# A change to a kernel

A Trainium2 kernel in raw Bass. Each change is traced through the code before it is run; then its result is given, and at the end why.

## The inputs

From the reference program:

~~~python
kernel_name = 'mk_prb_d2_jaxref_r4_91a37f'
~~~

The reference program's inputs, by name, type and shape:

~~~text
L0_attn_x: float32 [1, 4096, 256]
L0_attn_Wq: float32 [1024, 256]
L0_attn_Wk: float32 [1024, 256]
L0_attn_Wv: float32 [1024, 256]
L0_attn_Wo: float32 [256, 1024]
L0_attn_Wg: float32 [16, 256]
L0_attn_Wb: float32 [16, 256]
L0_attn_cq_w: float32 [1024, 1, 4]
L0_attn_cq_b: float32 [1024]
L0_attn_ck_w: float32 [1024, 1, 4]
L0_attn_ck_b: float32 [1024]
L0_attn_cv_w: float32 [1024, 1, 4]
L0_attn_cv_b: float32 [1024]
L0_ffn_router_w: float32 [16, 256]
L0_ffn_router_bias: float32 [16]
L0_ffn_up_proj: float32 [16, 256, 128]
L0_ffn_gate_proj: float32 [16, 256, 128]
L0_ffn_down_proj: float32 [16, 128, 256]
L0_ffn_sh_gate: float32 [256, 256]
L0_ffn_sh_up: float32 [256, 256]
L0_ffn_sh_down: float32 [256, 256]
L1_attn_Wq: float32 [256, 256]
L1_attn_bq: float32 [256]
L1_attn_Wk: float32 [256, 256]
L1_attn_bk: float32 [256]
L1_attn_Wv: float32 [256, 256]
L1_attn_bv: float32 [256]
L1_attn_Wo: float32 [256, 256]
L1_attn_bo: float32 [256]
L1_ffn_router_prob: float32 [4, 512, 4]
L1_ffn_norm_w: float32 [256]
L1_ffn_norm_b: float32 [256]
L1_ffn_q_w: float32 [256, 256]
L1_ffn_q_b: float32 [256]
L1_ffn_k_w: float32 [256, 256]
L1_ffn_k_b: float32 [256]
L1_ffn_v_w: float32 [256, 256]
L1_ffn_v_b: float32 [256]
L1_ffn_o_w: float32 [256, 256]
L1_ffn_o_b: float32 [256]
~~~

## The kernel

This version passes the check below. Parts that the changes do not touch are left out, as marked.

~~~python
from contextlib import ExitStack
import numpy as np
import concourse.bass as bass
from concourse import mybir
F32 = mybir.dt.float32
F16 = mybir.dt.float16
U32 = mybir.dt.uint32
ALU = mybir.AluOpType
ACT = mybir.ActivationFunctionType
AX = mybir.AxisListType
P = 128
T = 4096
D = 256
KC = D // P
NT = T // P
# ... lines 16 to 19 left out
C = 64
# ... lines 21 to 37 left out
def shape_constants():
    p = np.arange(P)
    half, s = p // C, p % C
    t = np.arange(C)
    eye = np.eye(P)
    same_head = (half[:, None] == half[None, :]).astype(float)
# ... lines 44 to 65 left out
    parts.update({
        "ones": np.ones((P, P)),
        "before": (p[:, None] < p[None, :]).astype(float),
        "tile_ends": np.tile(np.arange(NT) * P, (P, 1)).astype(float),
        "experts_up_to": (p[:, None] <= np.arange(NE)[None, :]) * (p[:, None] < NE) * 1.0,
        "slots_before": np.tile((p[:, None] < np.arange(NE)[None, :]) * (p[:, None] < NE) * float(P), (1, NT)),
        "tiles_before": np.repeat((p[:, None] < np.arange(NT)[None, :]) * (p[:, None] < NT) * 1.0, NE, 1),
# ... lines 73 to 87 left out
def wait_apart(eng, g, *waits):
    values = [eng.to_reg(value) for _, value in waits]
    eng.wait_ge(g.const_in, 16)
    for (sem, _), value in zip(waits, values):
        eng.wait_ge(sem, value)
def phase_norm_router(nc, g, ctx):
    def sb(name, shape, dt=F32):
        return ctx.enter_context(nc.sbuf_tensor(name, shape, dt))
# ... lines 96 to 98 left out
    def sem(name):
        sems.append(ctx.enter_context(nc.semaphore(name)))
        return sems[-1]
    G = BLK // P
    x_all = sb("x_all", [P, NT, D])
    stats = sb("stats", [P, G, 6])
    mean_var = sb("mean_var", [P, G, 2])
    var_eps = sb("var_eps", [P, G])
    rstd = sb("rstd", [P, G])
# ... lines 108 to 121 left out
    chosen = [sb(f"chosen{k}", [P, NT, NE]) for k in range(TOPK)]
    both = sb("both", [P, NT, NE])
    tile_sum = sb("tile_sum", [NT, NE])
    sum_before = sb("sum_before", [NT, NT, NE])
    n_tok = sb("n_tok", [NE, 1])
    above = sb("above", [NE, NT])
# ... lines 128 to 131 left out
    picked = [sb(f"picked{k}", [P, NT, NE]) for k in range(TOPK)]
    slot_f = sb("slot_f", [P, TOPK, NT])
# ... lines 134 to 152 left out
    xt_d, stage_d, kept_d, lin_d, z_d = (sem(s) for s in ("xt_d", "stage_d", "kept_d", "lin_d", "z_d"))
# ... lines 154 to 156 left out
        sem(s) for s in ("tile_sum_d", "tile_sum_s", "sum_before_d", "n_tok_d", "n_tok_s", "above_d", "n_tile_d", "n_tile_b_d"))
    last_tile_d, last_tile_s, done_by_d, owner_d, owner_s, slot_mm, picked_d, slot_d, slot_s = (
        sem(s) for s in ("last_tile_d", "last_tile_s", "done_by_d", "owner_d", "owner_s", "slot_mm", "picked_d", "slot_d", "slot_s"))
# ... lines 160 to 164 left out
    def _(sp):
# ... lines 166 to 176 left out
        sp.dma_start(late[0:NT, wide - EARLY_COLS:], g.const_d[0:NT, wide:]).then_inc(late_in, 16)
# ... lines 178 to 189 left out
    def _(dve):
# ... lines 191 to 193 left out
        def statistics(i):
            for r in range(G):
                v.bn_stats(stats[:, r, :], x_all[:, bass.ds(i * G + r, 1), :].rearrange("p a d -> p (a d)")).then_inc(stats_d, 1)
            for r in range(G):
                wait_apart(dve, g, (stats_d, i * G + (r + 1)))
                v.bn_aggr(mean_var[:, r, :], stats[:, r, :]).then_inc(mean_d, 1)
        def normalise(i):
# ... lines 201 to 203 left out
            for r in range(G):
                v.tensor_scalar(xn[:, r, :], x_all[:, bass.ds(i * G + r, 1), :].rearrange("p a d -> p (a d)"),
                                mean_var[:, r, 0:1], rstd[:, r:r + 1], ALU.subtract, ALU.mult).then_inc(xn_d, 1)
        def add_bias(i):
            dve.wait_ge(lin_d, i + 1)
            v.tensor_tensor(logits[:], p_logits[:, 0:G * WIDE].rearrange("p (r e) -> p r e", r=G)[:, :, 0:NE],
                            spread(router_b[:].unsqueeze(1), [P, G, NE]), ALU.add).then_inc(logit_d, 1)
        def route(i):
# ... lines 212 to 215 left out
            v.tensor_tensor(gap[:], top[:, :, 1], top[:, :, 0], ALU.subtract).then_inc(gap_d, 1)
# ... lines 217 to 221 left out
            v.tensor_scalar(total[:], gap_e[:], 1.0, None, ALU.add).then_inc(wt_d, 1)
# ... lines 223 to 225 left out
            v.tensor_scalar(g.weight[:, bass.ds(i * G, G), 0], share[:], 0.5, None, ALU.mult).then_inc(wt_d, 1)
            dve.wait_ge(wt_d, i * 5 + 4)
            v.tensor_tensor(g.weight[:, bass.ds(i * G, G), 1], g.weight[:, bass.ds(i * G, G), 0], gap_e[:], ALU.mult).then_inc(wt_d, 1)
# ... lines 229 to 247 left out
        dve.wait_ge(chosen_d, NT * TOPK)
        v.tensor_tensor(both[:], chosen[0][:], chosen[1][:], ALU.add).then_inc(both_d, 1)
        zg, zb = z_gates[:, :, 0:NPAIR], z_gates[:, :, NPAIR:]
        dve.wait_ge(z_d, NB)
        v.scalar_tensor_tensor(z_abs[:], zg, -1.0, zg, ALU.mult, ALU.max).then_inc(tail_v, 1)
        dve.wait_ge(tail_a, 2)
        v.scalar_tensor_tensor(log_decay[:], zg, 0.0, z_ln[:], ALU.min, ALU.subtract).then_inc(tail_v, 1)
        dve.wait_ge(tail_a, 3)
        v.tensor_scalar(b_exp[:], b_exp[:], 1.0, None, ALU.add).then_inc(tail_v, 1)
        dve.wait_ge(tail_v, 3)
        v.reciprocal(g.beta[:], b_exp[:]).then_inc(tail_v, 1)
        def slots():
            dve.wait_ge(late_in, 32)
            dve.wait_ge(tile_sum_d, 1)
            v.tensor_copy(tile_sum[:], p_logits[0:NT, 0:NE]).then_inc(tile_sum_s, 1)
            dve.wait_ge(tile_sum_s, 1)
            v.tensor_tensor(sum_before[:], late_c("tiles_before")[0:NT, :].rearrange("p (r e) -> p r e", e=NE),
                            spread(tile_sum[:].unsqueeze(1), [NT, NT, NE]), ALU.mult).then_inc(sum_before_d, 1)
# ... lines 266 to 270 left out
            v.tensor_reduce(n_tile[:], above[:], AX.X, ALU.add).then_inc(n_tile_d, 1)
            dve.wait_ge(n_tile_d, 1)
            v.tensor_scalar(n_tile_b[:], late_c("ones")[0:NE, :], n_tile[:], None, ALU.mult).then_inc(n_tile_b_d, 1)
# ... lines 274 to 278 left out
            for k in range(TOPK):
                v.tensor_tensor(picked[k][:], chosen[k][:], p_slot[:].rearrange("p (r e) -> p r e", e=NE), ALU.mult).then_inc(picked_d, 1)
            for k in range(TOPK):
                dve.wait_ge(picked_d, k + 1)
                v.tensor_reduce(slot_f[:, k, :], picked[k][:], AX.X, ALU.add).then_inc(slot_d, 1)
# ... lines 284 to 293 left out
    def _(pool):
        po = nc.gpsimd
        po.memset(g.minus_half[:], -0.5).then_inc(eps_d, 1)
        with looped(nc, pool, NB) as i:
            wait_apart(pool, g, (xn_d, i * G), (mean_d, i * G + G))
            po.tensor_scalar(var_eps[:], mean_var[:, :, 1], EPS, None, ALU.add).then_inc(eps_d, 1)
            pool.wait_ge(eps_d, i + 2)
            po.tensor_tensor(rstd[:], var_eps[:], spread(g.minus_half[:], [P, G]), ALU.pow).then_inc(rstd_d, 1)
# ... lines 302 to 305 left out
    def _(act):
        a = nc.scalar
        def stage(i):
# ... lines 309 to 322 left out
            last.then_inc(z_d, 1)
# ... lines 324 to 332 left out
        a.activation(z_exp[:], z_abs[:], ACT.Exp, scale=-1.0).then_inc(tail_a, 1)
        act.wait_ge(tail_a, 1)
        a.activation(z_ln[:], z_exp[:], ACT.Ln, bias=1.0).then_inc(tail_a, 1)
        a.activation(b_exp[:], z_gates[:, :, NPAIR:], ACT.Exp, scale=-1.0).then_inc(tail_a, 1)
    @block.tensor
    def _(pe):
# ... lines 339 to 341 left out
        def products(i):
# ... lines 343 to 349 left out
            pe.wait_ge(z_d, i)
# ... lines 351 to 355 left out
        def slots():
# ... lines 357 to 360 left out
            pe.wait_ge(z_d, NB)
            for e in range(NE):
                last = te.matmul(p_logits[0:NT, e:e + 1], both[:, :, e], ones[:, 0:1], start=True, stop=True)
# ... lines 364 to 366 left out
            te.matmul(p_gates[0:NE, 0:1], tile_sum[:], ones[0:NT, 0:1], start=True, stop=True).then_inc(n_tok_d, 1)
            pe.wait_ge(sum_before_d, 1)
            te.matmul(p_slot[:], ones[0:NT, :], sum_before[:].rearrange("p r e -> p (r e)"), start=False, stop=False)
# ... lines 370 to 385 left out
def phase_projections(nc, g, ctx):
    def sb(name, shape, dt=F32):
        return ctx.enter_context(nc.sbuf_tensor(name, shape, dt))
    sems = []
    def sem(name):
        sems.append(ctx.enter_context(nc.semaphore(name)))
        return sems[-1]
# ... lines 393 to 471 left out
    def _(act):
# ... lines 473 to 482 left out
        def logarithm(p, q):
# ... lines 484 to 486 left out
            a.activation(norm[:, q * QB:(q + 1) * QB], p_norm[q % 2][:], ACT.Ln, bias=tiny[:]).then_inc(ln_d, 1)
        def inverse_root(p, q):
            act.wait_ge(ln_d, p * QUARTERS + q + 1)
            piece = norm[:, q * QB:(q + 1) * QB]
            a.activation(piece, piece, ACT.Exp, scale=-0.5).then_inc(rec_d, 1)
        for j, n, p in groups():
            for b in range(NB):
# ... lines 494 to 502 left out
                a.activation(conv_of(n, p)[:, cols], p_proj[u % RING][:], ACT.Identity, bias=conv_b[:, n, p:p + 1], scale=conv_w[:, n, p, HALO:TAPS])
# ... lines 504 to 513 left out
    def _(dve):
        v = nc.vector
        dve.wait_ge(conv_in, 32)
        v.tensor_scalar(conv_w[:, QUERIES], conv_w[:, QUERIES], KD ** -0.5, None, ALU.mult).then_inc(scaled, 1)
        v.tensor_scalar(conv_b[:, QUERIES], conv_b[:, QUERIES], KD ** -0.5, None, ALU.mult).then_inc(scaled, 1)
        dve.wait_ge(scaled, 2)
        dve.wait_ge(cleared, 1)
        def taps(j, n, p, h):
            dve.wait_ge(raw_d, j * NB + (h + 1) * (NB // HALVES))
            rows = conv_of(n, p)[:, h * HB:(h + 1) * HB]
            for tap in range(HALO):
                if tap:
                    dve.wait_ge(tap_d, (j * HALVES + h) * (HALO - 1) + tap)
                v.scalar_tensor_tensor(rows, raw[:, j % 2, tap + h * HB:tap + (h + 1) * HB], conv_w[:, n, p, tap:tap + 1], rows,
                                       ALU.mult, ALU.add).then_inc(tap_d if tap < HALO - 1 else done_d, 1)
        def scale_keys(p, q):
            piece = conv_k[:, p % 2, q * QB:(q + 1) * QB]
            dve.wait_ge(rec_d, p * QUARTERS + q + 1)
            v.scalar_tensor_tensor(piece, norm[:, q * QB:(q + 1) * QB], 1e12, piece, ALU.min, ALU.mult).then_inc(key_d, 1)
# ... lines 533 to 542 left out
        po = nc.gpsimd
# ... lines 544 to 546 left out
def phase_delta(nc, g, ctx):
    def sb(name, shape, dt=F32):
        return ctx.enter_context(nc.sbuf_tensor(name, shape, dt))
# ... lines 550 to 552 left out
    def sem(name):
        sems.append(ctx.enter_context(nc.semaphore("d_" + name)))
        return sems[-1]
# ... lines 556 to 601 left out
    half_d, step_d, lowmm_d, lowc_d, upmm_d, up_d = (sem2(s) for s in ("half", "step", "lowmm", "lowc", "upmm", "up"))
# ... lines 603 to 611 left out
    class Couple:
        def __init__(self, eng, c, odd, uses):
# ... lines 614 to 623 left out
            self.key_loads = keep(uses * (16 * KEY_LOADS))
            self.odd, self.filled = odd, keep(uses * 16)
            self.emptied = None if self.first else keep(uses * 32 - 32)
# ... lines 627 to 684 left out
    def _(pe):
# ... lines 686 to 709 left out
        def half(n, x, k):
            freed = (rows_d[x], n.now) if k == 1 else (up_d[x], n.level[k - 1])
            wait_apart(pe, g, freed, (lowc_d[x], n.level[k]))
            each(p_pre[x], of(upper[x]), of(low_1[x] if k == 1 else inv_low[x])).then_inc(half_d[x], 1)
# ... lines 714 to 755 left out
        def one(post, pre, ahead):
# ... lines 757 to 771 left out
            if pre is not None:
                half(pre, 0, 1)
            if post is not None:
                new_state(post, 0)
            if pre is not None:
                half(pre, 1, 1)
            if post is not None:
                residual(post, 1)
            for k in range(1, NL):
                if pre is not None:
# ... lines 782 to 784 left out
                    half(pre, 0, k + 1)
                if post is not None and k <= 3:
                    (updates, outputs, new_state)[k - 1](post, 1)
                if pre is not None:
                    half(pre, 1, k + 1)
# ... lines 790 to 857 left out
    def _(dve):
# ... lines 859 to 863 left out
        def decays(n, x):
# ... lines 865 to 867 left out
            v.tensor_tensor(diff[x][:], sums[:, x], per_pair(g.cum, n.chunk[x]), ALU.subtract).then_inc(diff_d[x], 1)
# ... lines 869 to 873 left out
            v.scalar_tensor_tensor(k_g[:, r], k_t[:, r // 2, :, r % 2, :], -1.0, grow[:, r, :, 0:C], ALU.mult, ALU.mult).then_inc(kg_d[x], 1)
        def take_upper(n, x):
            dve.wait_ge(kk_d[x], n.now)
            v.tensor_tensor(low_1[x][:], p_pre[x][:], over_pairs(g.c("couples_low")), ALU.mult).then_inc(pairs_d[x], 1)
            dve.wait_ge(relb_d[x], n.now)
            v.tensor_tensor(upper[x][:], p_pre[x][:], upper[x][:], ALU.mult).then_inc(upper_d[x], 1)
        def attention(n, x):
# ... lines 881 to 885 left out
            v.tensor_tensor(qk[:, r], p_low[x][:], rel[:, r, :, 1:], ALU.mult).then_inc(att_d[x], 1)
        def take_updates(n, x):
            dve.wait_ge(udec_d, n.begun[x])
            dve.wait_ge(w_d, n.ended[x])
            v.tensor_tensor(u[:], p_b[:], per_pair(g.beta, n.chunk[x]), ALU.mult).then_inc(u_d, 1)
        def take_state(n, x):
            dve.wait_ge(sdec_d, n.ended[x])
            dve.wait_ge(new_d, n.ended[x])
            v.tensor_tensor(state[:], state_dec[:], p_b[:], ALU.add).then_inc(state_d, 1)
        def mask_step(n, x, k):
            dve.wait_ge(half_d[x], n.level[k])
            v.tensor_tensor(step[x][:], p_pre[x][:], over_pairs(masks[:, k - 1, :]), ALU.mult).then_inc(step_d[x], 1)
        def add_low(n, x, k):
            dve.wait_ge(lowmm_d[x], n.level[k + 1])
            v.tensor_tensor(inv_low[x][:], low_1[x][:], p_low[x][:], ALU.add).then_inc(lowc_d[x], 1)
        def add_up(n, x, k):
# ... lines 902 to 908 left out
            v.tensor_tensor(inv[x][:] if k < NL else inv_fin[:, n.ring[x]], inv[x][:], p_pre[x][:], ALU.add).then_inc(up_d[x], 1)
# ... lines 910 to 944 left out
    def _(pool):
        po = nc.gpsimd
# ... lines 947 to 950 left out
        def decay_state(n, x):
            pool.wait_ge(state_d, n.ended[x])
            po.tensor_tensor(state_dec[:], state[:], spread(grow[:, n.ring[x], :, C:C + 1], W), ALU.mult).then_inc(sdec_d, 1)
        def scale_rel(n, x):
            pool.wait_ge(half_d[x], n.level[0])
            pool.wait_ge(rel_d[x], n.now)
            po.tensor_tensor(upper[x][:], rel[:, n.ring[x], :, 0:C], per_pair(g.beta, n.chunk[x]), ALU.mult).then_inc(relb_d[x], 1)
        def first_inverse(n, x):
            pool.wait_ge(up_d[x], n.level[0])
            pool.wait_ge(upper_d[x], n.now)
            po.tensor_tensor(inv[x][:], upper[x][:], over_pairs(g.c("couples")), ALU.mult).then_inc(off_d[x], 1)
            pool.wait_ge(off_d[x], n.now)
            po.tensor_tensor(inv[x][:], over_pairs(g.c("eye_c")), inv[x][:], ALU.subtract).then_inc(inv1_d[x], 1)
        def first_low(n, x):
            pool.wait_ge(pairs_d[x], n.now)
            po.tensor_tensor(low_1[x][:], low_1[x][:], per_pair(beta_before, n.chunk[x]), ALU.mult).then_inc(scaled_d[x], 1)
            pool.wait_ge(scaled_d[x], n.now)
            po.tensor_tensor(low_1[x][:], over_pairs(g.c("eye_c")), low_1[x][:], ALU.add).then_inc(lowc_d[x], 1)
        def decay_updates(n, x):
            pool.wait_ge(u_d, n.ended[x])
            po.tensor_tensor(u_dec[:], u[:], spread(rel[:, n.ring[x], :, C:C + 1], W), ALU.mult).then_inc(udec_d, 1)
        def grow_queries(n, x):
# ... lines 973 to 975 left out
            po.tensor_tensor(q_t[:, r // 2, :, r % 2, :], q_t[:, r // 2, :, r % 2, :], grow[:, r, :, 1:], ALU.mult).then_inc(qg_d[x], 1)
# ... lines 977 to 1008 left out
def phase_experts(nc, g, ctx):
    def sb(name, shape, dt=F32):
        return ctx.enter_context(nc.sbuf_tensor(name, shape, dt))
    sems = []
    def sem(name):
        sems.append(ctx.enter_context(nc.semaphore("e_" + name)))
        return sems[-1]
    RING = 8
    LEAD = RING - 2
    SUB = BLK // P
# ... lines 1019 to 1036 left out
        sem(n) for n in ("xt", "xtc", "gu", "tanh", "silu", "glu", "ht", "htc", "dn", "y"))
# ... lines 1038 to 1043 left out
    def _(sp):
# ... lines 1045 to 1051 left out
        for c in range(KC):
            for half, w in ((slice(0, HID), "gate_p"), (slice(HID, 2 * HID), "up_w")):
                pieces.append((gate_up[:, c, :, half], g.given[w][:, c * P:(c + 1) * P, :].rearrange("e p h -> p e h")))
# ... lines 1055 to 1125 left out
        staged(one)
    @block.scalar
    def _(act):
        a = nc.scalar
        for b in range(NB):
            for u in range(2):
                n = 2 * b + u
                if n >= 2:
                    act.wait_ge(sglu_d, n - 1)
                act.wait_ge(sgu_d, n + 1)
                a.activation(sh_act[:, u, :], p_gate[u][:], ACT.Tanh, scale=0.5).then_inc(stanh_d, 1)
        def one(x, gu, h, dn):
            if x is not None:
                if x >= 2:
                    act.wait_ge(gu_d, x - 1)
                act.wait_ge(xt_d, x + 1)
                a.activation(x_t[:, x % 2], p_x[x % 2][:, 0:D].rearrange("p (c t) -> p c t", c=KC), ACT.Copy).then_inc(xtc_d, 1)
            if gu is not None:
                if gu >= 2:
                    act.wait_ge(glu_d, gu - 1)
                act.wait_ge(gu_d, gu + 1)
                a.activation(act_h[:, gu % 2, :], p_gu[gu % 2][:, 0:HID], ACT.Tanh, scale=0.5).then_inc(tanh_d, 1)
            if dn is not None:
                if dn >= RING:
                    act.wait_ge(y_out[dn % RING], dn // RING * 16)
                act.wait_ge(dn_d, dn + 1)
                a.activation(y[:, dn % RING, :], p_y[dn % 2][:, 0:D], ACT.Copy).then_inc(y_d, 1)
        staged(one)
    @block.vector
    def _(dve):
        v = nc.vector
        def shared_glu(n):
            b, u = divmod(n, 2)
            if b >= 2 and u == 0:
                dve.wait_ge(sout_d, (b - 1) * 2)
            dve.wait_ge(stanh_d, n + 1)
            v.scalar_tensor_tensor(sh_act[:, u, :], sh_act[:, u, :], 1.0, p_gate[u][:], ALU.add, ALU.mult).then_inc(ssilu_d, 1)
            dve.wait_ge(ssilu_d, n + 1)
            v.tensor_tensor(sh_hid[:, b % 2, u, :], sh_act[:, u, :], p_up[u][:], ALU.mult).then_inc(sglu_d, 1)
        def shared_add(b):
            for q in range(2):
                dve.wait_ge(sout_d, b * 2 + q + 1)
                kept = g.attn_tok[:, b * SUB + 2 * q:b * SUB + 2 * q + 2, :]
                v.scalar_tensor_tensor(kept, p_out[q][:].rearrange("p (s d) -> p s d", s=2), 0.5, kept, ALU.mult, ALU.add).then_inc(sadd_d, 1)
        for u in range(2):
            shared_glu(u)
        for b in range(NB):
            if b + 1 < NB:
                for u in range(2):
                    shared_glu(2 * (b + 1) + u)
            shared_add(b)
        def one(x, gu, h, dn):
            if gu is not None:
                act_n = act_h[:, gu % 2, :]
                dve.wait_ge(tanh_d, gu + 1)
                v.scalar_tensor_tensor(act_n, act_n, 1.0, p_gu[gu % 2][:, 0:HID], ALU.add, ALU.mult).then_inc(silu_d, 1)
                if gu >= 2:
                    dve.wait_ge(ht_d, gu - 1)
                dve.wait_ge(silu_d, gu + 1)
                v.tensor_tensor(hidden[:, gu % 2, :], act_n, p_gu[gu % 2][:, HID:2 * HID], ALU.mult).then_inc(glu_d, 1)
            if h is not None:
                if h >= 2:
                    dve.wait_ge(dn_d, h - 1)
                dve.wait_ge(ht_d, h + 1)
                v.tensor_copy(hid_t[:, h % 2, :], p_h[h % 2][:, 0:P]).then_inc(htc_d, 1)
        staged(one)
def phase_second_norm(nc, g, ctx):
    def sb(name, shape, dt=F32):
        return ctx.enter_context(nc.sbuf_tensor(name, shape, dt))
    def ps(name):
        return ctx.enter_context(nc.psum_tensor(name, [P, 512], F32))
    sems = []
    def sem(name):
        sems.append(ctx.enter_context(nc.semaphore("s_" + name)))
        return sems[-1]
    NQK = 2 * KC
    x_in = sb("x_tile", [P, 2, D])
    share = sb("share_tile", [P, 2, TOPK, D])
    x1 = sb("x1", [P, 2, D])
    stats = sb("s_stats", [P, 2, 2, 6])
# ... lines 1206 to 1211 stand in the diff
    xn1_t = sb("xn1_t", [P, 2, KC, P])
    z_t = sb("z_t", [P, 2, KC, P])
    kv_w = sb("kv_w", [P, KC, 2 * D])
    kv_b = sb("kv_b", [P, 2 * D])
    q_w = sb("q_w", [P, KC, D])
    q_b = sb("q_b", [P, KC])
    norm_wb = sb("norm_wb_sb", [P, KC, 2])
    norm_t = sb("norm_t", [P, 2, KC, NT])
    qk_w = sb("qk_w", [P, KC, 2 * D])
    qk_b = sb("qk_b", [P, NQK])
    v_w = sb("v_w", [P, KC, D])
    v_b = sb("v_b", [P, D])
    k_pre = sb("k_pre", [P, 2, D])
    k_min = sb("k_min", [P, 2, D])
    k_feat = sb("k_feat", [P, 2, D])
    v_ones = sb("v_ones", [P, 2, KC, P + 1])
    q_min = sb("q_min", [P, 2, KC, P])
    q_max = sb("q_max", [P, 2, KC, P])
    q_feat = sb("q_feat", [P, 2, KC, P])
    qk_f = sb("qk_f", [P, 2, NQK, P])
    qk_parts = sb("qk_parts", [P, 2, 2, NQK, P], F16)
    qk_rest = sb("qk_rest", [P, 2, NQK, P])
    zeros = sb("zeros", [P, BLK], F16)
    p_xn, p_z, p_kv, p_q, p_qk, p_v, p_sum = (
        ps(n) for n in ("ps_xn", "ps_z", "ps_kv", "ps_q", "ps_qk", "ps_v", "ps_sum"))
    w_in, ready, pad_out = sem("w_in"), sem("ready"), sem("pad_out")
# ... lines 1238 to 1245 stand in the diff
    f_d, hi_d, rest_d, lo_d, vout_d, base_d = (sem(n) for n in ("f", "hi", "rest", "lo", "vout", "base"))
    base_out = [sem(f"base_out{r}") for r in range(2)]
    q_out = [sem(f"q_out{r}") for r in range(2)]
    parts_out = [sem(f"parts_out{r}") for r in range(2)]
    LOADS = 9
    TILES = NT // EX
    READY = 2 * KC * EX + 1
    g.used_sems = sems
    class Tile:
        def __init__(self, t, r, uses):
            self.t, self.r, self.uses = t, r, uses
            self.free = max(t - 1, 0) if isinstance(t, int) else t - 1
    def steps(engine, one):
        def fixed(s):
            return Tile(s, s % 2, s // 2) if 0 <= s < NT else None
        for s in range(4):
            one(fixed(s + 1), fixed(s), fixed(s - 1), fixed(s - 2), fixed(s - 3))
        with looped(nc, engine, NT // 2 - 3) as i:
            tiles = [Tile(i * 2 + 1 + n, (n + 1) % 2, i + (n + 1) // 2) for n in range(6)]
            one(tiles[4], tiles[3], tiles[2], tiles[1], tiles[0])
            one(tiles[5], tiles[4], tiles[3], tiles[2], tiles[1])
        for s in range(NT - 2, NT + 3):
            one(fixed(s + 1), fixed(s), fixed(s - 1), fixed(s - 2), fixed(s - 3))
    block = ctx.enter_context(nc.Block())
    @block.sync
    def _(sp):
        rows = "(c p) n -> p c n"
        for dst, src in ((kv_w[:], g.given["lin_kv_t"].rearrange(rows, p=P)), (q_w[:], g.given["lin_q_t"].rearrange(rows, p=P)),
                         (qk_w[:], g.given["nest_qk_t"].rearrange(rows, p=P)), (v_w[:], g.given["nest_v_t"].rearrange(rows, p=P)),
                         (kv_b[:], g.given["lin_kv_b"].partition_broadcast(P)), (v_b[:], g.given["nest_v_b"].partition_broadcast(P)),
                         (q_b[:], g.given["lin_q_b"][:, :]), (qk_b[:], g.given["nest_qk_b"][:, :]), (norm_wb[:], g.given["norm_wb"][:, :, :])):
            sp.dma_start(dst, src).then_inc(w_in, 16)
        sp.wait_ge(cleared, 3)
        for n in (0, 1, NQK, NQK + 1):
            sp.dma_start(g.parts_d[n, :, T:], zeros[:]).then_inc(pad_out, 16)
        def load(n):
            sp.wait_ge(half_d, n.free)
            sp.dma_start(x_in[:, n.r, :], g.given["x"][bass.ds(n.t * P, P), :]).then_inc(x_d[n.r], 16)
        def one(ahead, a, b, c, d):
            if ahead is not None:
                load(ahead)
            if b is not None:
                wait_apart(sp, g, (base_d, b.t + 1))
                sp.dma_start(g.base_d[bass.ds(b.t * P, P), :], base[:, b.r, :]).then_inc(base_out[b.r], 16)
            if d is not None:
                wait_apart(sp, g, (qf_d, d.t + 1))
                sp.dma_start(g.lin_q_d[:, :, bass.ds(d.t * P, P)].rearrange("c p t -> p c t"), q_feat[:, d.r]).then_inc(q_out[d.r], 16)
                wait_apart(sp, g, (lo_d, d.t + 1))
                sp.dma_start(g.parts_d[:, :, bass.ds(d.t * P, P)].rearrange("n p t -> p n t"),
                             qk_parts[:, d.r].rearrange("p s n t -> p (s n) t")).then_inc(parts_out[d.r], 16)
        load(Tile(0, 0, 0))
        steps(sp, one)
        sp.wait_ge(pad_out, 64)
        for r in range(2):
            sp.wait_ge(base_out[r], 16 * NT // 2)
            sp.wait_ge(q_out[r], 16 * NT // 2)
            sp.wait_ge(parts_out[r], 16 * NT // 2)
    @block.gpsimd
    def _(pool):
        po = nc.gpsimd
        po.memset(zeros[:], 0.0).then_inc(cleared, 1)
        po.memset(v_ones[:], 1.0).then_inc(cleared, 1)
        po.memset(g.v_one[:], 1.0).then_inc(cleared, 1)
        def fetch(t):
            r = t % 2
            if t >= 2:
                pool.wait_ge(x1_d, t - 1)
            for k in range(TOPK):
# ... lines 1314 to 1351 stand in the diff
        pe.wait_ge(w_in, 16 * LOADS)
        def turn(b):
            t, r = b.t, b.r
            pe.wait_ge(xns_d, t)
            pe.wait_ge(xn1_d, t + 1)
            for c in range(KC):
                last = te.transpose(p_xn[:, c * P:(c + 1) * P], xn1[:, r, c * P:(c + 1) * P], g.c("eye"))
            last.then_inc(xnt_d, 1)
            pe.wait_ge(zs_d, t)
            pe.wait_ge(z_d, t + 1)
            for c in range(KC):
                last = te.transpose(p_z[:, c * P:(c + 1) * P], z[:, r, c * P:(c + 1) * P], g.c("eye"))
            last.then_inc(zt_d, 1)
        def linear(n):
            t, r = n.t, n.r
            pe.wait_ge(vone_d, t)
            pe.wait_ge(kpre_d, t)
            pe.wait_ge(xns_d, t + 1)
            for c in range(KC):
                last = te.matmul(p_kv[:], xn1_t[:, r, c, :], kv_w[:, c, :], start=c == 0, stop=c == KC - 1)
            last.then_inc(kv_d, 1)
            pe.wait_ge(qmax_d, t * KC)
            for m in range(KC):
                for c in range(KC):
                    last = te.matmul(p_q[:, m * P:(m + 1) * P], q_w[:, c, m * P:(m + 1) * P], xn1_t[:, r, c, :], start=c == 0, stop=c == KC - 1)
            last.then_inc(q_d, 1)
        def nested_values(n):
            t, r = n.t, n.r
            pe.wait_ge(vout_d, t)
            pe.wait_ge(zs_d, t + 1)
            for c in range(KC):
                last = te.matmul(p_v[:, 0:D], z_t[:, r, c, :], v_w[:, c, :], start=c == 0, stop=c == KC - 1)
            last.then_inc(v_d, 1)
        def nested_queries_keys(n):
            t, r = n.t, n.r
            pe.wait_ge(f_d, t)
            for m in range(NQK):
                for c in range(KC):
                    last = te.matmul(p_qk[:, m * P:(m + 1) * P], qk_w[:, c, m * P:(m + 1) * P], z_t[:, r, c, :], start=c == 0, stop=c == KC - 1)
            last.then_inc(qk_d, 1)
        def sums(d):
            t, r = d.t, d.r
            pe.wait_ge(acc_d, t + 1)
            pe.wait_ge(kf_d, t + 1)
            for c in range(KC):
                last = te.matmul(p_sum[:, c * (P + 1):(c + 1) * (P + 1)], k_feat[:, r, c * P:(c + 1) * P], v_ones[:, r, c, :], start=True, stop=True)
            last.then_inc(sum_d, 1)
        def one(ahead, a, b, c, d):
            if d is not None:
                sums(d)
            if c is not None:
                linear(c)
                nested_values(c)
            if b is not None:
                turn(b)
            if c is not None:
                nested_queries_keys(c)
        steps(pe, one)
    @block.scalar
    def _(act):
        a_ = nc.scalar
        act.wait_ge(ready, READY)
        def key_exp(n):
            act.wait_ge(kmin_d, n.t + 1)
            a_.activation(k_min[:, n.r, :], k_min[:, n.r, :], ACT.Exp).then_inc(kexp_d, 1)
# ... lines 1417 to 1422 stand in the diff
            act.wait_ge(xnt_d, t + 1)
            a_.activation(xn1_t[:, r], p_xn[:, 0:D].rearrange("p (c t) -> p c t", c=KC), ACT.Copy).then_inc(xns_d, 1)
            wait_apart(act, g, (qk_d, b.free), (zt_d, t + 1))
            for c in range(KC):
                last = a_.activation(z_t[:, r, c, :], p_z[:, c * P:(c + 1) * P], ACT.Identity,
                                     bias=norm_t[:, 1, c, bass.ds(t, 1)], scale=norm_t[:, 0, c, bass.ds(t, 1)])
            last.then_inc(zs_d, 1)
        def high(n):
            t, r = n.t, n.r
            act.wait_ge(rest_d, n.free)
            act.wait_ge(qk_d, t + 1)
            for m in range(NQK):
                last = a_.activation(qk_f[:, r, m, :], p_qk[:, m * P:(m + 1) * P], ACT.Identity, bias=qk_b[:, m:m + 1], scale=QK_SCALE)
            last.then_inc(f_d, 1)
            act.wait_ge(parts_out[r], n.uses * 16)
            act.wait_ge(f_d, t + 1)
            a_.activation(qk_parts[:, r, 0], qk_f[:, r], ACT.Copy).then_inc(hi_d, 1)
        def low(d):
# ... lines 1441 to 1446 stand in the diff
                low(d)
            if c is not None:
# ... lines 1449 to 1454 stand in the diff
    @block.vector
    def _(dve):
        v = nc.vector
        dve.wait_ge(w_in, 16 * LOADS)
        dve.wait_ge(cleared, 3)
        keep = g.c("keep").rearrange("p (c e) -> p c e", c=KC)
        for n in range(2):
            for c in range(KC):
                for e in range(EX):
                    v.tensor_scalar(norm_t[:, n, c, e * TILES:(e + 1) * TILES], spread(keep[:, c, e:e + 1], [P, TILES]),
                                    norm_wb[:, c, n:n + 1], None, ALU.mult).then_inc(ready, 1)
        v.tensor_scalar(qk_b[:], qk_b[:], QK_SCALE, None, ALU.mult).then_inc(ready, 1)
        v.memset(g.kv_sum[:], 0.0).then_inc(acc_d, 1)
        def residual(a):
            t, r = a.t, a.r
            dve.wait_ge(x_d[r], a.uses * 16 + 16)
            dve.wait_ge(base_d, a.free)
            v.tensor_tensor(x1[:, r, :], x_in[:, r, :], g.attn_tok[:, bass.ds(t, 1), :].rearrange("p a d -> p (a d)"), ALU.add).then_inc(half_d, 1)
            dve.wait_ge(routed_in[r], a.uses * 32 + 32)
            for k, (done, ready) in enumerate(((half_d, routed_d), (routed_d, x1_d))):
                dve.wait_ge(done, t + 1)
                v.scalar_tensor_tensor(x1[:, r, :], share[:, r, k, :], g.weight[:, bass.ds(t, 1), k], x1[:, r, :], ALU.mult, ALU.add).then_inc(ready, 1)
            wait_apart(dve, g, (x1_d, t + 1))
            v.bn_stats(stats[:, r, 0, :], x1[:, r, :]).then_inc(st1_d, 1)
            wait_apart(dve, g, (st1_d, t + 1))
# ... lines 1480 to 1497 stand in the diff
            dve.wait_ge(kf_d, n.free)
            dve.wait_ge(kv_d, t + 1)
            v.tensor_tensor(k_pre[:, r, :], p_kv[:, 0:D], kv_b[:, 0:D], ALU.add).then_inc(kpre_d, 1)
            v.tensor_tensor(v_ones[:, r, :, 0:P], p_kv[:, D:].rearrange("p (c t) -> p c t", c=KC),
                            kv_b[:, D:].rearrange("p (c t) -> p c t", c=KC), ALU.add).then_inc(vone_d, 1)
            dve.wait_ge(kpre_d, t + 1)
            v.tensor_scalar(k_min[:, r, :], k_pre[:, r, :], 0.0, None, ALU.min).then_inc(kmin_d, 1)
        def queries(n):
            t, r = n.t, n.r
            dve.wait_ge(qf_d, n.free)
            dve.wait_ge(q_d, t + 1)
            for c in range(KC):
                v.tensor_scalar(q_min[:, r, c, :], p_q[:, c * P:(c + 1) * P], q_b[:, c:c + 1], 0.0, ALU.add, ALU.min).then_inc(qmin_d, 1)
# ... lines 1511 to 1516 stand in the diff
            v.tensor_tensor(g.v_one[:, bass.ds(t, 1), :, 0:3:2, :].rearrange("p a n h d -> p (a n) h d"),
                            p_v[:, 0:D].rearrange("p (n h d) -> p n h d", h=2, d=DF), v_b[:].rearrange("p (n h d) -> p n h d", h=2, d=DF),
                            ALU.add).then_inc(vout_d, 1)
        def sums(d):
            t = d.t
            dve.wait_ge(acc_d, t + 1)
            dve.wait_ge(sum_d, t + 1)
            v.tensor_tensor(g.kv_sum[:].rearrange("p c n -> p (c n)"), g.kv_sum[:].rearrange("p c n -> p (c n)"),
                            p_sum[:, 0:KC * (P + 1)], ALU.add).then_inc(acc_d, 1)
        def one(ahead, a, b, c, d):
            if a is not None:
                residual(a)
            if d is not None:
                sums(d)
            if c is not None:
                keys_values(c)
            if a is not None:
                normed(a)
# ... lines 1535 to 1543 stand in the diff
        return ctx.enter_context(nc.sbuf_tensor(name, shape, dt))
    sems = []
    def sem(name):
        sems.append(ctx.enter_context(nc.semaphore("a_" + name)))
        return sems[-1]
    HP = HF // 2
    NKT = T // P
    KB = T // BLK
    SUB = BLK // P
    ROW = 3 * DF
    KR = ROW + 1
    VW = 2 * DF
    HALF = P // 2
    NUM = (slice(0, DF), slice(3 * DF, P))
    DEN = (slice(DF, 2 * DF), slice(2 * DF, 3 * DF))
    NMAX = 2 * SUB * KB
    MAX_END = NKT - 3
    EARLY = NMAX - 2 * MAX_END
    ROW_AT = (ROW, ROW - DF)
    PIECES = 8
    PW = BLK // PIECES
    MAX_ROW = 2.0 ** 15
    FINAL_AT = (20, 22, 24, 26)
    DENS_AT, DENR_AT = (1, 4), 2 * PIECES + 1
    NUMS_AT = (3, 7)
    keys = sb("keys", [P, HF, T], F16)
    queries = sb("queries", [P, HP, 2, BLK], F16)
    eye_h = sb("eye_h", [P, P], F16)
    prob = sb("prob", [P, 2, 2, BLK])
    part_max = sb("part_max", [P, 2 * SUB, KB])
    row_max = sb("row_max", [P, 2 * SUB])
    neg_max = sb("neg_max", [P, 2 * SUB], F16)
    o_raw = sb("o_raw", [P, BLK])
    o_inv = sb("o_inv", [P, BLK])
    o_num = sb("o_num", [P, BLK])
    attn = sb("attn", [P, KC, BLK])
    lin_q = sb("lin_q", [P, KC, BLK])
    kv_block = sb("kv_block", [P, KC, P])
    ks_block = sb("ks_block", [P, KC, P])
    den = sb("den", [P, KC, BLK])
    lin = sb("lin", [P, KC, BLK])
    lin_o = sb("lin_o", [P, KC, D])
    nest_o = sb("nest_o", [P, KC, D])
    nest_ob = sb("nest_ob", [P, KC, NB, D])
    bias = sb("bias", [P, D])
    nest_b = sb("nest_b", [P, D])
    bias_b = sb("bias_b", [P, NB, D])
    base = sb("base_block", [P, SUB, D])
    out = sb("out_tile", [P, SUB, D])
    p_s = [ctx.enter_context(nc.psum_tensor(f"p_s{n}", [P, 2, BLK], F32)) for n in range(2)]
    p_m = [ctx.enter_context(nc.psum_tensor(f"p_m{n}", [P, BLK], F32)) for n in range(2)]
    p_o = ctx.enter_context(nc.psum_tensor("p_o", [P, BLK], F32))
    p_f = ctx.enter_context(nc.psum_tensor("p_f", [P, BLK], F32))
    w_in, cleared, ready = sem("w_in"), sem("cleared"), sem("ready")
    keys_in = [sem(f"keys_in{n}") for n in range(HP)]
    q_in = [sem(f"q_in{n}") for n in range(HP)]
    s_d, exp_d, pv_d, mm_d, red_d, max_d, neg_d, row_d, rowc_d = (
        sem(n) for n in ("s", "exp", "pv", "mm", "red", "max", "neg", "row", "rowc"))
    o_d, num_d, inv_d, attn_d = sem("o"), sem("num"), sem("inv"), sem("attn")
    lq_in, base_in, dens_d, dene_d, denr_d, nums_d, lin_d, fin_d, bb_d, out_d, out_out = (
        sem(n) for n in ("lq_in", "base_in", "dens", "dene", "denr", "nums", "lin", "fin", "bb", "out", "out_out"))
    LOADS = 6
    READY = 3 * NB + sum(D >> (b * EX // NB) < D for b in range(NB)) + 2 * KC
    g.used_sems = sems
    def place(h):
        return h // (HF // KC), (h % (HF // KC)) * DF
    def blocks(engine, one):
        one(0, None)
        with looped(nc, engine, NB - 1) as i:
            one(i + 1, i)
    def max_steps(j):
        start = EARLY + 2 * j if j < MAX_END else 2 * (j - MAX_END)
        return range(start, start + 2)
    def max_step(k):
        hh, rest = divmod(k, NMAX // 2)
        return (hh,) + divmod(rest, KB)
    block = ctx.enter_context(nc.Block())
    @block.sync
    def _(sp):
        def load_queries(b, p):
# ... lines 1624 to 1628 left out
        for p in range(HP):
# ... lines 1630 to 1634 left out
            if p == 0:
                for dst, src in ((lin_o[:], g.given["lin_o_t"].rearrange("(c p) n -> p c n", p=P)),
                                 (nest_o[:], g.given["nest_o_t"].rearrange("(c p) n -> p c n", p=P)),
                                 (bias[:], g.given["lin_o_b"].partition_broadcast(P)), (nest_b[:], g.given["nest_o_b"].partition_broadcast(P))):
# ... lines 1639 to 1642 left out
        def one(b, before):
            sp.wait_ge(nums_d, b * KC)
            sp.dma_start(lin_q[:], g.lin_q_d[:, :, bass.ds(b * BLK, BLK)].rearrange("c p t -> p c t")).then_inc(lq_in, 16)
            for p in range(HP):
                sp.wait_ge(s_d, (b * HP + p + 1) * NKT)
                load_queries(b + 1, p)
                if p == 0:
# ... lines 1650 to 1652 left out
                    sp.dma_start(base[:], g.base_d[bass.ds(b * BLK, BLK), :].rearrange("(s p) d -> p s d", p=P)).then_inc(base_in, 16)
# ... lines 1654 to 1657 left out
    def _(pool):
        po = nc.gpsimd
# ... lines 1660 to 1666 left out
        for b in range(NB):
            e = b * EX // NB
            m = D >> e
            for c in range(KC):
                po.tensor_scalar(nest_ob[:, c, b, 0:m], nest_o[:, c, 0:m], keep[:, c, e:e + 1], None, ALU.mult).then_inc(ready, 1)
            po.tensor_tensor(bias_b[:, b, 0:m], bias[:, 0:m], nest_b[:, 0:m], ALU.add).then_inc(ready, 1)
            if m < D:
                po.tensor_copy(bias_b[:, b, m:], bias[:, m:]).then_inc(ready, 1)
        for c in range(KC):
            po.tensor_tensor(kv_block[:, c, :], g.kv_sum[:, c, 0:P], g.c("head_block"), ALU.mult).then_inc(ready, 1)
            po.tensor_scalar(ks_block[:, c, :], g.c("head_block"), g.kv_sum[:, c, P:], None, ALU.mult).then_inc(ready, 1)
        pool.wait_ge(ready, READY)
        def normalise(n, p):
            for hh in range(2):
# ... lines 1681 to 1684 left out
                po.tensor_tensor(attn[at:at + DF, c, :], o_num[DEN[hh], :], o_inv[DEN[hh], :], ALU.mult).then_inc(attn_d, 1)
        def one(b, before):
            for p in range(HP):
                if p == 0:
# ... lines 1689 to 1692 left out
                    po.tensor_tensor(base[:], base[:], spread(bias_b[:, bass.ds(b, 1), :], [P, SUB, D]), ALU.add).then_inc(bb_d, 1)
# ... lines 1694 to 1804 left out
    def _(act):
# ... lines 1806 to 1816 left out
        def one(b, before):
            for p in range(HP):
                n = b * HP + p
                for j in range(NKT):
                    act.wait_ge(pv_d, n * NKT + (j - 1) if before is not None or p > 0 or j > 0 else 0)
                    act.wait_ge(s_d, n * NKT + (j + 1))
                    a.activation(prob[:, j % 2], p_s[j % 2][:], ACT.Exp, scale=SCORE_SCALE).then_inc(exp_d, 1)
# ... lines 1824 to 1832 left out
    def _(dve):
# ... lines 1834 to 1838 left out
        def max_end(n):
# ... lines 1840 to 1843 left out
            v.tensor_scalar(neg_max[:], row_max[:], -1.0 / MAX_ROW, None, ALU.mult).then_inc(neg_d, 1)
# ... lines 1845 to 1851 left out
        def add_base(b, s):
            if s == 0:
                dve.wait_ge(bb_d, b + 1)
                dve.wait_ge(out_out, b * 16)
            dve.wait_ge(fin_d, b * SUB + (s + 1))
            v.tensor_tensor(out[:, s, :], p_f[:, 0:D], base[:, s, :], ALU.add).then_inc(out_d, 1)
# ... lines 1858 to 1862 left out
        def one(b, before):
            for p in range(HP):
# ... lines 1865 to 1871 left out
                for j in range(NKT):
# ... lines 1873 to 1880 left out
                    if p == 0 and before is not None and j - 1 in FINAL_AT:
                        add_base(before, FINAL_AT.index(j - 1))
                    if p == 1 and j - 1 in DENS_AT:
# ... lines 1884 to 1887 left out
                        v.tensor_scalar(den[:, c, :], p_f[:], 1e-6, None, ALU.add).then_inc(dene_d, 1)
# ... lines 1889 to 1893 left out
                    if p == 3 and j - 1 in NUMS_AT:
# ... lines 1895 to 1899 left out
                        v.tensor_tensor(lin[:, c, :], p_f[:], den[:, c, :], ALU.mult).then_inc(lin_d, 1)
# ... lines 1901 to 1905 left out
        for s in range(SUB):
            add_base(NB - 1, s)
# ... lines 1908 to 1916 left out
def build(nc, shapes):
# ... lines 1918 to 1928 left out
    g.base_d = nc.dram_tensor("base_d", (T, D), F32, kind="Internal").ap()
    with ExitStack() as whole:
        def sb(name, shape, dt=F32):
            return whole.enter_context(nc.sbuf_tensor(name, shape, dt))
# ... lines 1933 to 1939 left out
        g.slot = sb("slot", [P, NT, TOPK], U32)
        g.weight = sb("weight", [P, NT, TOPK])
# ... lines 1942 to 1946 left out
        with ExitStack() as until_sum:
# ... lines 1948 to 1962 left out
            g.attn_tok = until_norm.enter_context(nc.sbuf_tensor("attn_tok", [P, NT, D], F32, side="right"))
# ... lines 1964 to 1969 left out
        g.v_one = sb("v_one", [P, NT, HF // 2, 3, DF])
# ... lines 1971 to 2014 left out
~~~

## The check

Each version is built for the chip and then run in the instruction-level simulator with its race detector on. The run must end, and the outputs must be finite and agree with the reference within bounds. A version can fail by a data race, a semaphore race, a deadlock, NaN or inf, wrong values, a read of memory that it has not written, or a refusal by the build. The simulator fills memory that was never written with NaN and refuses most reads of bytes that still belong to an earlier tile.

## Change 1, to the kernel above

~~~diff
--- before.py
+++ after.py
@@ -1206,6 +1206,7 @@
     mean_var = sb("s_mean_var", [P, 2, 2, 2])
     var_eps = sb("s_var_eps", [P, 2, 2])
     rstd = sb("s_rstd", [P, 2, 2])
+    shift = sb("s_shift", [P, 2, 2])
     xn1 = sb("xn1", [P, 2, D])
     base = sb("base", [P, 2, D])
     z = sb("z", [P, 2, D])
@@ -1238,8 +1239,8 @@
     cleared = sem("cleared")
     x_d = [sem(f"x_in{r}") for r in range(2)]
     routed_in = [sem(f"routed_in{r}") for r in range(2)]
-    half_d, routed_d, x1_d, st1_d, mv1_d, ve1_d, rs1_d, xn1_d, st2_d, mv2_d, ve2_d, rs2_d, z_d = (
-        sem(n) for n in ("half", "routed", "x1", "st1", "mv1", "ve1", "rs1", "xn1", "st2", "mv2", "ve2", "rs2", "z"))
+    half_d, routed_d, x1_d, st1_d, mv1_d, ve1_d, rs1_d, sh1_d, xn1_d, st2_d, mv2_d, ve2_d, rs2_d, sh2_d, z_d = (
+        sem(n) for n in ("half", "routed", "x1", "st1", "mv1", "ve1", "rs1", "sh1", "xn1", "st2", "mv2", "ve2", "rs2", "sh2", "z"))
     xnt_d, xns_d, zt_d, zs_d, kv_d, q_d, qk_d, v_d = (sem(n) for n in ("xnt", "xns", "zt", "zs", "kv", "q", "qk", "v"))
     kpre_d, vone_d, kmin_d, kexp_d, kf_d, sum_d, acc_d, qmin_d, qmax_d, qexp_d, qf_d = (
         sem(n) for n in ("kpre", "vone", "kmin", "kexp", "kf", "sum", "acc", "qmin", "qmax", "qexp", "qf"))
@@ -1314,38 +1315,28 @@
                 po.indirect_dma_start(share[:, r, k, :], None, g.y_d[:, :], bass.IndirectOffsetOnAxis(ap=g.slot[:, t, k:k + 1], axis=0)
                                       ).then_inc(routed_in[r], 16)
         fetch(0)
-        def root(a, n, mv_d, ve_d, rs_d, used_d):
+        def root(a, n, mv_d, ve_d, rs_d, sh_d, used_d):
             r = a.r
             wait_apart(pool, g, (used_d, a.free), (mv_d, a.t + 1))
             po.tensor_scalar(var_eps[:, r, n:n + 1], mean_var[:, r, n, 1:2], EPS, None, ALU.add).then_inc(ve_d, 1)
             pool.wait_ge(ve_d, a.t + 1)
             po.tensor_tensor(rstd[:, r, n:n + 1], var_eps[:, r, n:n + 1], g.minus_half[:], ALU.pow).then_inc(rs_d, 1)
-        def add_base(a):
-            pool.wait_ge(base_out[a.r], a.uses * 16)
-            pool.wait_ge(xn1_d, a.t + 1)
-            po.tensor_tensor(base[:, a.r, :], x1[:, a.r, :], xn1[:, a.r, :], ALU.add).then_inc(base_d, 1)
-        def query_features(c):
-            pool.wait_ge(q_out[c.r], c.uses * 16)
-            pool.wait_ge(qmax_d, c.t * KC + KC)
-            pool.wait_ge(qexp_d, c.t + 1)
-            po.tensor_tensor(q_feat[:, c.r], q_max[:, c.r], q_min[:, c.r], ALU.add).then_inc(qf_d, 1)
+            pool.wait_ge(rs_d, a.t + 1)
+            po.tensor_scalar(shift[:, r, n:n + 1], mean_var[:, r, n, 0:1], rstd[:, r, n:n + 1], -1.0, ALU.mult, ALU.mult).then_inc(sh_d, 1)
         def remainders(d):
             pool.wait_ge(lo_d, d.free)
             pool.wait_ge(hi_d, d.t + 1)
             po.tensor_tensor(qk_rest[:, d.r], qk_f[:, d.r], qk_parts[:, d.r, 0], ALU.subtract).then_inc(rest_d, 1)
         for s in range(NT + 3):
-            a, c, d = (Tile(t, t % 2, t // 2) if 0 <= t < NT else None for t in (s, s - 2, s - 3))
+            a, d = (Tile(t, t % 2, t // 2) if 0 <= t < NT else None for t in (s, s - 3))
+            if a is not None:
+                root(a, 0, mv1_d, ve1_d, rs1_d, sh1_d, xn1_d)
             if s + 1 < NT:
                 fetch(s + 1)
             if a is not None:
-                root(a, 0, mv1_d, ve1_d, rs1_d, xn1_d)
+                root(a, 1, mv2_d, ve2_d, rs2_d, sh2_d, z_d)
             if d is not None:
                 remainders(d)
-            if a is not None:
-                root(a, 1, mv2_d, ve2_d, rs2_d, z_d)
-                add_base(a)
-            if c is not None:
-                query_features(c)
     @block.tensor
     def _(pe):
         te = nc.tensor
@@ -1417,6 +1408,17 @@
         def query_exp(n):
             act.wait_ge(qmin_d, n.t * KC + KC)
             a_.activation(q_min[:, n.r], q_min[:, n.r], ACT.Exp).then_inc(qexp_d, 1)
+        def normed(a):
+            t, r = a.t, a.r
+            act.wait_ge(xnt_d, a.free)
+            act.wait_ge(base_d, a.free)
+            wait_apart(act, g, (sh1_d, t + 1))
+            a_.activation(xn1[:, r, :], x1[:, r, :], ACT.Identity, bias=shift[:, r, 0:1], scale=rstd[:, r, 0:1]).then_inc(xn1_d, 1)
+        def nested(a):
+            t, r = a.t, a.r
+            act.wait_ge(zt_d, a.free)
+            wait_apart(act, g, (sh2_d, t + 1))
+            a_.activation(z[:, r, :], xn1[:, r, :], ACT.Identity, bias=shift[:, r, 1:2], scale=rstd[:, r, 1:2]).then_inc(z_d, 1)
         def keep_turned(b):
             t, r = b.t, b.r
             act.wait_ge(q_d, b.free)
@@ -1441,6 +1443,8 @@
             act.wait_ge(rest_d, d.t + 1)
             a_.activation(qk_parts[:, d.r, 1], qk_rest[:, d.r], ACT.Copy).then_inc(lo_d, 1)
         def one(ahead, a, b, c, d):
+            if a is not None:
+                normed(a)
             if c is not None:
                 key_exp(c)
             if d is not None:
@@ -1449,6 +1453,8 @@
                 query_exp(c)
             if b is not None:
                 keep_turned(b)
+            if a is not None:
+                nested(a)
             if c is not None:
                 high(c)
         steps(act, one)
@@ -1480,18 +1486,10 @@
             v.bn_aggr(mean_var[:, r, 0, :], stats[:, r, 0, :]).then_inc(mv1_d, 1)
         def normed(a):
             t, r = a.t, a.r
-            dve.wait_ge(xnt_d, a.free)
-            dve.wait_ge(rs1_d, t + 1)
-            v.tensor_scalar(xn1[:, r, :], x1[:, r, :], mean_var[:, r, 0, 0:1], rstd[:, r, 0:1], ALU.subtract, ALU.mult).then_inc(xn1_d, 1)
             wait_apart(dve, g, (xn1_d, t + 1))
             v.bn_stats(stats[:, r, 1, :], xn1[:, r, :]).then_inc(st2_d, 1)
             wait_apart(dve, g, (st2_d, t + 1))
             v.bn_aggr(mean_var[:, r, 1, :], stats[:, r, 1, :]).then_inc(mv2_d, 1)
-        def nested(a):
-            t, r = a.t, a.r
-            dve.wait_ge(zt_d, a.free)
-            dve.wait_ge(rs2_d, t + 1)
-            v.tensor_scalar(z[:, r, :], xn1[:, r, :], mean_var[:, r, 1, 0:1], rstd[:, r, 1:2], ALU.subtract, ALU.mult).then_inc(z_d, 1)
         def keys_values(n):
             t, r = n.t, n.r
             dve.wait_ge(sum_d, n.free)
@@ -1511,6 +1509,13 @@
                 v.tensor_scalar(q_max[:, r, c, :], p_q[:, c * P:(c + 1) * P], q_b[:, c:c + 1], 0.0, ALU.add, ALU.max).then_inc(qmax_d, 1)
             dve.wait_ge(kexp_d, t + 1)
             v.scalar_tensor_tensor(k_feat[:, r, :], k_pre[:, r, :], 0.0, k_min[:, r, :], ALU.max, ALU.add).then_inc(kf_d, 1)
+        def add_base(a):
+            wait_apart(dve, g, (base_out[a.r], a.uses * 16))
+            v.tensor_tensor(base[:, a.r, :], x1[:, a.r, :], xn1[:, a.r, :], ALU.add).then_inc(base_d, 1)
+        def query_features(n):
+            dve.wait_ge(q_out[n.r], n.uses * 16)
+            wait_apart(dve, g, (qmax_d, n.t * KC + KC), (qexp_d, n.t + 1))
+            v.tensor_tensor(q_feat[:, n.r], q_max[:, n.r], q_min[:, n.r], ALU.add).then_inc(qf_d, 1)
         def values(n):
             t = n.t
             dve.wait_ge(v_d, t + 1)
@@ -1535,9 +1540,10 @@
             if c is not None:
                 queries(c)
             if a is not None:
-                nested(a)
+                add_base(a)
             if c is not None:
                 values(c)
+                query_features(c)
         steps(dve, one)
 def phase_attention(nc, g, ctx):
     def sb(name, shape, dt=F32):
~~~

### Trace

1. Hunks in order.
 - Buffers: new SBUF tensor `shift` [P,2,2] F32, 16 bytes per partition.
 - Semaphores: `sh1_d`, `sh2_d` are added.
 - Pool: `root` gains a third instruction writing `shift`. `add_base` and `query_features` leave Pool. The order per trip becomes root 0, fetch(s+1), root 1, remainders.
 - ScalarE: new `normed` (writes `xn1`) and `nested` (writes `z`), placed first and after `keep_turned`.
 - VectorE: `normed` keeps only the statistics. `nested` is removed. `add_base` and `query_features` arrive, the first where `nested` stood, the second after `values`.

2. Operand legality. `po.tensor_scalar(shift..., mean_var[..0:1], rstd[..], -1.0, ALU.mult, ALU.mult)` has one [P,1] pointer scalar and one immediate, all in SBUF. `activation` with pointer bias and scale on SBUF is the form `z_t` already uses. The values: rstd·x + (−mean·rstd) equals (x−mean)·rstd up to rounding. LayerNorm-like inputs have modest mean, so cancellation is small. Identity is used already in `keep_turned`. The new tensor is 16 bytes per partition; two semaphores are added to a phase whose total, with those held outside it, cannot be formed from the printed lines.

3. Who writes the new reads? `shift[:, r, 0:1]` is written by root 0 (`sh1_d`), `shift[:, r, 1:2]` by root 1 (`sh2_d`). ScalarE waits `sh1_d >= t+1` and `sh2_d >= t+1`. Each semaphore has one incrementer per tile, on one queue. `rstd` is covered too: shift's instruction waited `rs_d >= t+1`. The read of `x1` by ScalarE follows from sh1 ← rs1 ← ve1 ← mv1 ← st1 ← x1_d, a chain of waits on completion.

4. Reuse of `var_eps`, `rstd`, `shift`. Root 0 for tile t waits `(used_d, a.free)` = `xn1_d >= t-1`, so xn1 of tile t−2 is complete and its reads of `rstd[:, r, 0]` and `shift[:, r, 0]` are over. Root 1 waits `z_d >= t-1`: z of tile t−2 is done. The slot parity matches, t−2 having the same r. Pool's own `var_eps` at t−2 was consumed before `rs_d` of t−2, on which its shift waited. Closed by `wait_apart(pool, g, (used_d, a.free), ...)`.

5. Reuse of `xn1`. ScalarE writes xn1[r] for t. Readers of tile t−2: PE transpose (`xnt_d >= a.free` = t−1, done), VectorE bn_stats (`st2_d`), VectorE add_base (`base_d >= t-1`, done), ScalarE `nested` (t−2). Is the bn_stats read covered? base_d of t−2 comes from VectorE after it waited... `add_base` itself waits only for base_out, while bn_aggr waited `st2_d >= t-1` on the same engine before add_base. The sequence is wait st2, bn_aggr, queries, add_base, so base_d implies st2 observed. Also sh1_d for t goes through VectorE work later than that. ScalarE's own nested(t−2) read of xn1: its order against the write at t. `z_d` of t−2: PE waited `z_d >= t-1` before `zt_d` of t−2; ScalarE `keep_turned(t-1)` at step t waits (zt_d, t), but that comes after `normed(t)`. At step t−1 `keep_turned(t-2)` waits `(zt_d, t-1)`, which comes before `normed(t)` at step t. Closed.

6. Reuse of `z`. `nested(t)` waits `zt_d >= t-1`, so PE's read at t−2 is finished. `z_t` is a different buffer. The only reader of `z` is the transpose. Closed.

7. Reuse of `x1`. Residual(t) on VectorE writes x1[r]; readers of tile t−2 are ScalarE `normed`, VectorE bn_stats and VectorE add_base. `residual` waits `dve.wait_ge(base_d, a.free)` = `base_d >= t-1`, so add_base(t−2) completed. Does that cover ScalarE's read? VectorE `normed(t-2)` waited `(xn1_d, t-1)` before bn_stats and before that add_base. Yes. bn_stats stats 0 at t−2 was awaited via `st1_d`.

8. `stats` and `mean_var`. bn_stats on stats[r,0] at t overwrites what bn_aggr of t−2 read; `mv1_d` of t−2 led to sh1, xn1 and then VectorE's wait `xn1_d >= t-1`. bn_aggr at t writes mean_var[r,0], formerly read by VectorE's tensor_scalar, now by Pool's shift at t−2: sh1 ≥ t−1 → xn1 ≥ t−1 → VectorE. Good. mean_var[r,1] is written in `normed(t)` on VectorE; Pool's shift for n=1 of t−2 reads mean_var[r,1,0] and var_eps reads [r,1,1]. Which wait makes VectorE know that sh2 of t−2 is done? VectorE no longer waits for `rs2_d`. At t it waited `xn1_d >= t+1`. ScalarE's xn1(t) followed keep_turned(t−2) with zt_d ≥ t−1, whose PE wait `z_d >= t-1` followed sh2 ≥ t−1. Chain: sh2(t−2) → z(t−2) → zt(t−2) → ScalarE → xn1(t) → VectorE bn_aggr. Closed. stats[r,1] has st2 → bn_aggr(t−2) → mv2 → the same chain.

9. `base`. VectorE writes base[r] after `base_out[r] >= uses*16`; the store of t−2 has completed. base_out[r] receives one DMA per slot in flight, since t's store follows base_d t+1, which follows this wait. Add_base's read of xn1 has `xn1_d >= t+1` earlier on VectorE; x1's final value has `wait_apart(dve, g, (x1_d, t + 1))`.

10. `q_feat`. Waits: `q_out >= uses*16`, qmax and qexp. Readers: the store only. VectorE `queries(n)` at t writes q_min and q_max after `qf_d >= n.free` = t−1, so query_features(t−2) completed. ScalarE `query_exp(t)` writes q_min in place after `qmin_d`, after that same wait. q_out and parts_out are awaited on SP at d-stage: SP's store at step t+3 needs qf_d t+1, given at step t+2. Fine.

11. Deadlock, step t, stages a=t, b=t−1, c=t−2, d=t−3. VectorE order: residual(t), sums(t−3), keys_values(t−2), normed(t), queries(t−2), add_base(t), values(t−2), query_features(t−2). ScalarE: normed(t), key_exp(t−2), low(t−3), query_exp(t−2), keep_turned(t−1), nested(t), high(t−2). PE: sums(t−3), linear and nested_values(t−2), turn(t−1), nested_queries_keys(t−2).
 - ScalarE normed(t) needs sh1(t), from Pool root 0 at trip t, needing mv1(t) from residual(t), which needs base_d t−1 (step t−2) and routed_in(t), fetched at trip t−1. It also needs xnt_d ≥ t−1: turn(t−2) at PE step t−1. Good.
 - VectorE keys_values(t−2) precedes normed(t): needs kv_d, from PE linear(t−2), needing xns(t−2) from ScalarE step t−1, and vone_d and kpre_d ≥ t−2 (previous step). kf_d ≥ t−3, step t−2. Good. sums(t−3) needs kf(t−3), step t−1. Good.
 - VectorE queries(t−2): q_d from linear, needs qmax from the previous step; then kexp(t−2), ScalarE after normed(t), needing kmin from keys_values. Good.
 - ScalarE low(t−3) needs rest(t−3): Pool remainders at trip t, after root 1(t). Root 1(t) waits mv2(t), from VectorE normed(t), which waits xn1(t), already issued on ScalarE before low. VectorE normed(t) needs keys_values(t−2), not low. Root 1 also waits `z_d >= t-1`, nested(t−2), step t−2. No cycle.
 - But Pool trip t has fetch(t+1) between, waiting `x1_d >= t`: residual(t−1), past. Good.
 - low's result lo gates remainders at d.free. Pool root 1 does not depend on ScalarE low. Good.
 - ScalarE keep_turned(t−1): xnt(t−1) and zt(t−1), PE turn(t−1), needing xns_d ≥ t−1 (step t−1), z(t−1) step t−1; qk_d ≥ b.free = t−2 is nested_queries_keys(t−3), step t−1. q_d ≥ t−2. Fine.
 - PE turn(t−1) comes after linear(t−2) and nested_values(t−2), whose vout_d ≥ t−2 is values(t−3), step t−1. Fine.
 - VectorE query_features(t−2) needs qexp, before ScalarE high; q_out from SP needs qf(t−4). Values need v_d. Fine. high(t−2) needs qk_d t−1, from PE f_d ≥ t−2, previous.
 
12. The first and last trips. t=0: `a.free`=0 and all reuse waits pass; `base_d` 0 passes. In the loop, `a.free` = t−1 as an expression, as elsewhere. Last: NT+2=34, only d=31 runs; nothing new. The t−1 form and `wait_apart` are used with register values. VectorE's SBUF pairs in add_base start on partition 0.

13. Was anything else resting on removed waits? SP load waits `half_d`, unchanged. Fetch(t+1) overwrites share[r] after x1_d ≥ t. `g.minus_half` and eps are unchanged. ScalarE's first `normed` follows `act.wait_ge(ready, READY)`; `ready` does not depend on ScalarE. Inside `residual`, the loop variable `ready` is local to VectorE's function. The phase end: every final semaphore increment of Pool/ScalarE is in the Block. ScalarE's xn1 read in nested(t): written on the same engine, and sh2(t) ← mv2 ← VectorE's wait xn1. Closed.

14. Weighing. Every rewritten buffer has a chain, and the order at each step admits no cycle. The riskiest access is VectorE's bn_aggr into mean_var[r,1] after the `rs2_d` wait left; it is closed by ScalarE's `(zt_d, t + 1)` in `keep_turned` ahead of the next tile's xn1. The residual risk is register pressure from the extra register waits and the transitive tracking by the race detector. A pass is expected.

Verdict before the run: it passes the check (chance of passing: 84 in 100).

### Result

The version passed the check. It also gave the right result on a Trainium2 chip.

## Why change 1 passed

A near version failed with a data race:

~~~text
RaceCondition: Single-core race (core 0)
READ(q_max) without proper synchronization with prior op WRITE(q_max) which is DVE instruction #2222, but this READ is only synchronized with DVE instructions through #2221.
Prior Instruction I-18831 : DVE TensorScalarPtr out=[dt.float32@q_max_set+128:[[512, 128], [1, 128]]] in=[dt.float32@ps_q_set+128:[[512, 128], [1, 128]], dt.float32@q_b_set+1:[[2, 128], [1, 1]], 0] op0=AluOpType.add reverse0=False op1=AluOpType.max reverse1=False apply_transpose=False is_tensor_scalar_addr=False is_scalar_tensor_tensor=False is_tensor_tensor_scan=False negate_second_output=False  update:S[s_qmax]++1
[cut]
~~~

From that version to this one:

~~~diff
--- before.py
+++ after.py
@@ -1515,5 +1515,5 @@
         def query_features(n):
             dve.wait_ge(q_out[n.r], n.uses * 16)
-            wait_apart(dve, g, (qexp_d, n.t + 1))
+            wait_apart(dve, g, (qmax_d, n.t * KC + KC), (qexp_d, n.t + 1))
             v.tensor_tensor(q_feat[:, n.r], q_max[:, n.r], q_min[:, n.r], ALU.add).then_inc(qf_d, 1)
         def values(n):
~~~

The easiest place to break is the move of `query_features` to VectorE. That engine also writes `q_max`, so the wait on its own semaphore looks spare. It is not. In `queries` each `c` issues a `q_min` write and then a `q_max` write, and ScalarE's `query_exp` waits only for `(qmin_d, n.t * KC + KC)`. `qexp_d` therefore proves the last `q_min` complete and says nothing of the `q_max` issued after it.

The near version kept only `(qexp_d, n.t + 1)`. Its message names the unordered write: `q_max_set+128` with `q_b_set+1`, the `c = 1` piece, instruction #2222. The read is ordered only through #2221, likely the `q_min` write of `c = 1`. The printed part does not name the reader. The passing line adds `(qmax_d, n.t * KC + KC)`, which needs both `q_max` increments of the tile.

The deciding rule is that on VectorE a same-engine read after write needs a completion wait or an explicit drain. The message shows the checker applying it. The Trainium skill's VectorE page says the pipeline DRAIN does not make such a read safe, though it measured that one intervening op removed the staleness. The `k_feat` instruction of `queries`, `add_base` and `values` stand between here, and the near version's effect on a chip is not run.

The other moved accesses hold through waits of their own, among them those on `sh1_d`, `sh2_d`, `xn1_d`, `base_d`, `xnt_d`, `zt_d`, `base_out` and `q_out`.

The trace in hindsight. The forecast was right. Step 10 touched the deciding place with "Waits: `q_out >= uses*16`, qmax and qexp", but did not say why qexp alone falls short; steps 5, 7 and 8 closed the `xn1`, `x1` and `mean_var` reuse, and step 11 the cycles. Step 14 ranked `mean_var[r,1]` riskiest, which its chain does close. Step 2 is false in "activation with pointer bias and scale on SBUF is the form `z_t` already uses": the `z_t` activation reads `p_z`, which is in PSUM. The result is unaffected, as ScalarE reads both memories. Step 10 is also false in "q_out and parts_out are awaited on SP at d-stage": there SP waits for `qf_d` and `lo_d` and its stores increment `q_out` and `parts_out`, which VectorE's `query_features` and ScalarE's `high` await, while SP waits for them only after its last step. The slot reuse still holds through those waits. The result settles step 14's doubts on register pressure and the detector's transitive tracking, step 2's on cancellation for these inputs, and the semaphore total that step 2 could not form.

To carry over. When an elementwise step moves onto the engine that produces one of its operands, keep the wait on that producer's semaphore, and check which write each remaining wait proves: one met through another engine may cover an earlier instruction and miss the last.
